# A change to a kernel

A Trainium2 kernel in raw Bass. Each change is traced through the code before it is run; then its result is given, and at the end why.

## The inputs

From the reference program:

~~~python
kernel_name = 'mk_seq_postln_d1_jaxref_r4_b1a3d0'
~~~

The reference program's inputs, by name, type and shape:

~~~text
L0_attn_x: float32 [4, 2048, 256]
L0_attn_norm_w: float32 [256]
L0_attn_in_proj_w: float32 [1024, 256]
L0_attn_out_proj_w: float32 [256, 512]
L0_attn_conv_w_f: float32 [512, 1, 4]
L0_attn_conv_b_f: float32 [512]
L0_attn_xproj_w_f: float32 [48, 512]
L0_attn_dtproj_w_f: float32 [512, 16]
L0_attn_dtproj_b_f: float32 [512]
L0_attn_A_log_f: float32 [512, 16]
L0_attn_D_f: float32 [512]
L0_attn_conv_w_b: float32 [512, 1, 4]
L0_attn_conv_b_b: float32 [512]
L0_attn_xproj_w_b: float32 [48, 512]
L0_attn_dtproj_w_b: float32 [512, 16]
L0_attn_dtproj_b_b: float32 [512]
L0_attn_A_log_b: float32 [512, 16]
L0_attn_D_b: float32 [512]
L0_ffn_gate_w: float32 [10, 256]
L0_ffn_gate_b: float32 [10]
L0_ffn_expert_w: float32 [8, 256, 256]
L0_ffn_expert_b: float32 [8, 256]
~~~

## The kernel

This version passes the check below. Parts that the changes do not touch are left out, as marked.

~~~python
import concourse.bass as bass
from concourse import mybir
from contextlib import ExitStack
B, L, DM = 4, 2048, 256
DI, NS, TAPS, RANK = 512, 16, 4, 16
P = 128
T = 512
NCH = B * L // T
CPB = L // T
CT = DI // P
TT = T // P
KC = DM // P
HALO = TAPS - 1
SEG = T + 2
NE, NR = 8, 10
EPS = 1e-5
EXP_AND_LOG = "natural_log_exp_and_others"
HUGE = 3.0e38
SERIES_A, SERIES_B, SERIES_C = 3 ** -0.5, -(3 ** 0.5) / 4, 13 / 16
LOG_MARGIN = 8e-8
ON_DVE = ()
# ... lines 22 to 30 stand in the diff
    return sum((m in ON_DVE) == on_dve for m in range(n))
def wait(eng, sem, value):
    if not isinstance(value, int) or value > 0:
        eng.wait_ge(sem, value)
def hold(eng, sem, value, spare):
    eng.wait_ge(sem, value)
    eng.sem_inc(spare, 1)
def rank_of_backward(i):
    return (i & (NCH - CPB)) + (CPB - 1 - (i & (CPB - 1)))
def mamba_moe(nc, x, in_w, out_w, norm_w, conv_w, conv_b, xproj_w, dt_w, dt_b, a_log, d_skip,
              gate_w, gate_b, expert_w, expert_b, out):
    fp32, bf16 = mybir.dt.float32, mybir.dt.bfloat16
    ALU, ACT, AX = mybir.AluOpType, mybir.ActivationFunctionType, mybir.AxisListType
    y_dram = [nc.dram_tensor(f"y_dir{d}", [NCH, P, CT * T], fp32, kind="Internal").ap() for d in (0, 1)]
    z_dram = nc.dram_tensor("silu_z", [NCH, P, CT * T], fp32, kind="Internal").ap()
    x_chunk = x.rearrange("(c t p) e -> c p t e", t=TT, p=P)
    out_chunk = out.rearrange("(c t p) e -> c p t e", t=TT, p=P)
    ctx = ExitStack()
    with ctx:
        def sem(name):
            return ctx.enter_context(nc.semaphore(name))
        with ExitStack() as one:
            def sb(name, shape, dt=fp32):
                return one.enter_context(nc.sbuf_tensor(name, shape, dt))
            def pb(name, shape):
                return one.enter_context(nc.psum_tensor(name, shape, fp32))
            ident = sb("ident", [P, P])
            w_in = sb("w_in", [P, KC, 2 * DI])
            w_x = sb("w_x", [P, 2, CT, P])
            w_dt = sb("w_dt", [RANK, 2, DI])
            taps = sb("taps", [P, 2, CT, TAPS])
            tap_diag = sb("tap_diag", [P, 2, CT, PE_TAPS, P])
            skip = sb("skip", [P, 2, CT])
            b_conv = sb("b_conv", [P, 2, CT])
            b_dt = sb("b_dt", [P, 2, CT])
            w_norm = sb("w_norm", [P, KC])
            neg_a = sb("neg_a", [P, 2, CT, NS])
            row_sel = sb("row_sel", [P, 32], bf16)
            limits = sb("limits", [P, 2, NCH + 1])
# ... lines 70 to 76 stand in the diff
            xi = sb("xi", [P, 2, CT, T + HALO])
# ... lines 78 to 84 stand in the diff
            series = sb("series", [P, CT, T])
# ... lines 86 to 92 stand in the diff
            ys = sb("ys", [P, CT, T])
            y_ps = pb("y_ps", [P, CT, T])
            b_ps = pb("b_ps", [P, T])
            c_ps = pb("c_ps", [P, T])
            work = [pb(f"work{k}", [P, T]) for k in (0, 1)]
            spare = sem("spare")
            s_small = sem("s_small")
            s_xproj = sem("s_xproj")
            s_ident = sem("s_ident")
            s_sel = sem("s_sel")
            s_zeroed = sem("s_zeroed")
            s_diags = sem("s_diags")
            s_aexp = sem("s_aexp")
            s_nega = sem("s_nega")
            s_xpad = sem("s_xpad")
            x_loaded = sem("x_loaded")
            sq_done = sem("sq_done")
            rstd_mid = sem("rstd_mid")
            rstd_done = sem("rstd_done")
            xn_done = sem("xn_done")
            xT_ready = sem("xT_ready")
            xT_taken = sem("xT_taken")
            xi_ready = sem("xi_ready")
            xi_taken = sem("xi_taken")
            conv_ready = sem("conv_ready")
            conv_taken = sem("conv_taken")
            halo_moved = sem("halo_moved")
            z_ready = sem("z_ready")
            z_taken = sem("z_taken")
            silu_done = sem("silu_done")
            sz_ready = sem("sz_ready")
            sz_stored = sem("sz_stored")
            xdbl_ready = sem("xdbl_ready")
            high_ready = sem("high_ready")
            dt_taken = sem("dt_taken")
            rest_ready = sem("rest_ready")
            mid_ready = sem("mid_ready")
            split_done = sem("split_done")
            pre_ready = sem("pre_ready")
            pre_taken = sem("pre_taken")
            e_ready = sem("e_ready")
            square_ready = sem("square_ready")
            series_ready = sem("series_ready")
            log_ready = sem("log_ready")
            soft_ready = sem("soft_ready")
            delta_ready = sem("delta_ready")
            dx_ready = sem("dx_ready")
            b_ready = sem("b_ready")
            c_ready = sem("c_ready")
            c_copied = sem("c_copied")
            decay_ready = sem("decay_ready")
            carry_in = sem("carry_in")
            drive_ready = sem("drive_ready")
            scan_done = sem("scan_done")
# ... lines 147 to 158 left out
            def carry_column(d):
                return 0 if d == 0 else SEG - 1
# ... lines 161 to 163 left out
                with eng.Fori(1, NCH) as i:
                    unit(i, 0, False)
                    unit(i, 1, False)
            def last_tap(d):
                return HALO if d == 0 else 0
            def tiles_at(slots, slot):
                return [m for m in range(CT) if slots[m] == slot]
            block = one.enter_context(nc.Block())
            @block.sync
            def _(sp):
                sp.dma_start(w_norm[:, :], norm_w).then_inc(s_small, 16)
                sp.dma_start(w_in[:, :, :], in_w.rearrange("(k p) e -> p k e", p=P)).then_inc(s_small, 16)
                sp.dma_start(xb[:, :, :], x_chunk[0, :, :, :]).then_inc(x_loaded, 16)
                for d in (0, 1):
                    sp.dma_start(taps[:, d, :, :], conv_w[d]).then_inc(s_small, 16)
                    sp.dma_start(b_conv[:, d, :], conv_b[d]).then_inc(s_small, 16)
                    sp.dma_start(skip[:, d, :], d_skip[d]).then_inc(s_small, 16)
                    sp.dma_start(b_dt[:, d, :], dt_b[d]).then_inc(s_small, 16)
                    sp.dma_start(neg_a[:, d, :, :], a_log[d]).then_inc(s_small, 16)
                sp.dma_start(w_dt[:, :, :], dt_w.rearrange("d r e -> r d e")).then_inc(s_small, 16)
                sp.wait_ge(s_xpad, 1)
                for d in (0, 1):
                    w = xproj_w[d].rearrange("(t p) e -> p t e", p=P)
                    sp.dma_start(w_x[:, d, :, 0:RANK], w[:, :, 0:RANK]).then_inc(s_xproj, 16)
                    for q in (1, 2, 3):
                        sp.dma_start(w_x[:, d, :, 32 * q:32 * q + 32], w[:, :, RANK:RANK + 2 * NS]).then_inc(s_xproj, 16)
                sp.wait_ge(xT_ready, 2)
                sp.dma_start(xb[:, :, :], x_chunk[rank_of_backward(0), :, :, :]).then_inc(x_loaded, 16)
                def unit(i, d, first):
                    u = 2 * i + d
                    j = (i + 1) % NCH if isinstance(i, int) else (i + 1) & (NCH - 1)
                    hold(sp, xT_ready, 2 * (u + 1) + 2, spare)
                    sp.dma_start(xb[:, :, :], x_chunk[j if d == 0 else rank_of_backward(j), :, :, :]).then_inc(x_loaded, 16)
                    if not first:
                        hold(sp, y_taken, u, spare)
                        c = i if d == 1 else rank_of_backward(i - 1)
                        sp.dma_start(y_dram[1 - d][c, :, :], ys[:, :, :].rearrange("p t n -> p (t n)")).then_inc(y_stored, 16)
                    if d == 1:
                        hold(sp, sz_ready, i + 2, spare)
                        sp.dma_start(z_dram[j, :, :], sz[:, :, :].rearrange("p t n -> p (t n)")).then_inc(sz_stored, 16)
                sp.wait_ge(sz_ready, 1)
                sp.dma_start(z_dram[0, :, :], sz[:, :, :].rearrange("p t n -> p (t n)")).then_inc(sz_stored, 16)
                run(sp, unit)
                sp.wait_ge(y_taken, 2 * NCH)
                sp.dma_start(y_dram[1][rank_of_backward(NCH - 1), :, :], ys[:, :, :].rearrange("p t n -> p (t n)")).then_inc(y_stored, 16)
                sp.wait_ge(y_stored, 16 * 2 * NCH)
                sp.wait_ge(sz_stored, 16 * (NCH + 1))
                sp.wait_ge(x_loaded, 16 * (2 * NCH + 2))
# ... lines 212 to 221 stand in the diff
                            last.then_inc(xT_ready, 1)
                    for m in tiles_at(XI_SLOT, slot):
                        if m == 0:
                            pe.wait_ge(xT_taken, 2 * p + 2)
                        if m >= 2:
                            pe.wait_ge(xi_taken, 4 * p + m - 1)
                        for k in range(KC):
                            last = nc.tensor.matmul(w[m % 2][:, :], w_in[:, k, m * P:(m + 1) * P], xnT[:, k, :],
                                                    start=(k == 0), stop=(k == KC - 1))
                        last.then_inc(xi_ready, 1)
                def project(slot, p, d, j):
                    q = XDBL
                    for m in tiles_at(CONV_SLOT, slot):
                        if m == 0:
                            pe.wait_ge(xi_taken, 4 * p + 4)
                        if m >= 2:
                            pe.wait_ge(conv_taken, 4 * p + m - 1)
                        for k in range(PE_TAPS):
                            at = k if d == 0 else HALO - k
                            last = nc.tensor.matmul(w[m % 2][:, :], tap_diag[:, d, m, k, :], xi[:, d, m, at:at + T],
                                                    start=(k == 0), stop=(k == PE_TAPS - 1))
# ... lines 243 to 249 stand in the diff
                            last = nc.tensor.matmul(w[m % 2][:, :], w_in[:, k, DI + m * P:DI + (m + 1) * P], xnT[:, k, :],
                                                    start=(k == 0), stop=(k == KC - 1))
# ... lines 252 to 259 stand in the diff
                    if slot in (q + 1, q + 2):
                        for m in (2 * (slot - q) - 2, 2 * (slot - q) - 1):
                            if m == 0:
                                pe.wait_ge(dt_taken, p + 1)
                            if m == 1:
                                pe.wait_ge(rest_ready, p + 1)
                            if m >= 2:
                                pe.wait_ge(pre_taken, 4 * p + m - 1)
                            last = nc.tensor.matmul(w[(m + 1) % 2][:, :], w_dt[:, d, m * P:(m + 1) * P], dt_in[:, :], start=True, stop=True)
                            last.then_inc(pre_ready, 1)
                def reduce(u, m):
                    if m in ON_DVE:
                        pe.wait_ge(hc_dve, N_DVE * u + before(m, True) + 1)
                    else:
                        pe.wait_ge(hc_pool, N_POOL * u + before(m, False) + 1)
                    for t in range(CT):
                        last = nc.tensor.matmul(y_ps[:, t, :], ident[:, :], state[:, m % RING, t, 1:T + 1], start=(m == 0), stop=(m == NS - 1))
                    last.then_inc(reduced, 1)
                def unit(i, d, first):
                    u = 2 * i + d
                    for n in range(NS):
                        wait(pe, drive_ready, 16 * u + n)
                        if n == 0:
                            pe.wait_ge(split_done, u + 1)
                        nc.tensor.matmul(b_ps[:, :], row_sel[:, n:n + 1].to_broadcast([P, P]), parts[:, d, :],
                                         start=True, stop=True).then_inc(b_ready, 1)
                        if (n - 1) in ON_DVE:
                            pe.wait_ge(hc_dve, N_DVE * u + before(n, True))
                        else:
                            wait(pe, c_copied, N_POOL * u + before(n, False))
                        nc.tensor.matmul(c_ps[:, :], row_sel[:, NS + n:NS + n + 1].to_broadcast([P, P]), parts[:, d, :],
                                         start=True, stop=True).then_inc(c_ready, 1)
                        if n < LAG and not first:
                            reduce(u - 1, NS - LAG + n)
                        if n == LAG:
                            wait(pe, y_taken, u)
# ... lines 296 to 313 stand in the diff
            @block.scalar
            def _(act):
                def front(slot, p, d):
                    if slot == 12:
                        for k in range(KC):
                            act.wait_ge(xT_ready, 2 * p + k + 1)
                            nc.scalar.activation(xnT[:, k, :], work[k][:, :], ACT.Copy, scale=w_norm[:, k:k + 1]).then_inc(xT_taken, 1)
                    for m in tiles_at(XI_SLOT, slot - 1):
                        act.wait_ge(xi_ready, 4 * p + m + 1)
                        if m == 0:
# ... lines 324 to 350 stand in the diff
                        nc.scalar.activation(parts[:, d, :], work[0][:, :], ACT.Copy).then_inc(high_ready, 1)
                        nc.scalar.activation(dt_in[:, :], work[0][0:RANK, :], ACT.Copy).then_inc(dt_taken, 1)
                    if slot in (q + 2, q + 3):
                        for m in (2 * (slot - q) - 4, 2 * (slot - q) - 3):
                            act.wait_ge(pre_ready, 4 * p + m + 1)
                            if m == 0:
                                wait(act, series_ready, p)
                            nc.scalar.activation(ebuf[:, m, :], work[(m + 1) % 2][:, :], ACT.Abs, bias=b_dt[:, d, m:m + 1])
                            nc.scalar.activation(delta[:, d, m, :], work[(m + 1) % 2][:, :], ACT.Relu, bias=b_dt[:, d, m:m + 1]).then_inc(pre_taken, 1)
                    if slot == q + 3:
                        act.wait_ge(pre_taken, 4 * p + 4)
# ... lines 362 to 381 stand in the diff
                            else:
                                act.wait_ge(carry_pool, N_POOL * (u - 2) + before(n, False) + 1)
                        if not (first and n < RING):
                            act.wait_ge(reduced, 16 * u + n - RING + 1)
                        nc.scalar.activation(state[:, n % RING, :, carry_column(d)], carry[:, d, n, :], ACT.Copy).then_inc(carry_in, 1)
                        if n not in ON_DVE:
                            c = N_POOL * u + before(n, False)
                            act.wait_ge(c_ready, 16 * u + n + 1)
# ... lines 390 to 396 stand in the diff
                            for t in range(CT):
                                last = nc.scalar.activation(ys[:, t, :], xc[:, d, t, :], ACT.Copy, scale=skip[:, d, t:t + 1])
                            last.then_inc(skip_made, 1)
                        front(n, u + 2, d)
                        project(n, u + 1, 1 - d, i + d)
                act.wait_ge(s_small, 16 * SMALL)
                nc.scalar.preload_act_table_set(EXP_AND_LOG)
                nc.scalar.activation(neg_a[:, :, :, :], neg_a[:, :, :, :], ACT.Exp).then_inc(s_aexp, 1)
                act.wait_ge(s_nega, 1)
                act.wait_ge(s_zeroed, 6)
                normalise(0)
                for slot in range(NS + 1):
                    front(slot, 0, 0)
                for slot in range(NS):
                    project(slot, 0, 0, 0)
# ... lines 412 to 417 stand in the diff
                def normalise(p):
                    dve.wait_ge(rstd_done, p + 1)
                    for t in range(TT):
                        last = nc.vector.tensor_scalar(xb[:, t, :], xb[:, t, :], rstd[:, t:t + 1], None, ALU.mult)
                    last.then_inc(xn_done, 1)
                def project(slot, p, d, j):
                    q = XDBL
                    for m in tiles_at(CONV_SLOT, slot):
                        dve.wait_ge(conv_ready, 4 * p + m + 1)
                        if m == 0:
                            wait(dve, skip_made, p - 1)
# ... lines 429 to 447 stand in the diff
                                                       op0=ALU.add, op1=ALU.mult).then_inc(series_ready, 1)
                    if slot == q + 6:
                        dve.wait_ge(series_ready, p + 1)
                        dve.wait_ge(log_ready, p + 1)
                        nc.vector.scalar_tensor_tensor(out=series[:, :, :], in0=ys[:, :, :], scalar=LOG_MARGIN, in1=series[:, :, :],
                                                       op0=ALU.add, op1=ALU.min).then_inc(soft_ready, 1)
                    if slot == q + 7:
                        dve.wait_ge(soft_ready, p + 1)
                        nc.vector.tensor_tensor(out=delta[:, d, :, :], in0=delta[:, d, :, :], in1=series[:, :, :], op=ALU.add).then_inc(delta_ready, 1)
                def take_y(u):
                    dve.wait_ge(reduced, 16 * u)
                    dve.wait_ge(skip_made, u)
                    nc.vector.tensor_tensor(out=ys[:, :, :], in0=ys[:, :, :], in1=y_ps[:, :, :], op=ALU.add).then_inc(y_taken, 1)
# ... lines 461 to 468 stand in the diff
                        if not (first and n < RING):
# ... lines 470 to 480 stand in the diff
                            dve.wait_ge(scan_done, 16 * u + n + 1)
                            dve.wait_ge(c_ready, 16 * u + n + 1)
                            if n == ON_DVE[0]:
                                dve.wait_ge(limit_set, u + 1)
                            nc.vector.tensor_scalar(carry[:, d, n, :], state[:, n % RING, :, last_column(d)],
                                                    limit_now[:, d, 0:1], limit_now[:, d, 1:2], ALU.min, ALU.max).then_inc(carry_dve, 1)
                            dve.wait_ge(carry_dve, N_DVE * u + before(n, True) + 1)
                            nc.vector.tensor_tensor(out=state[:, n % RING, :, 1:T + 1], in0=state[:, n % RING, :, 1:T + 1],
                                                    in1=c_ps[:, :].unsqueeze(1).to_broadcast([P, CT, T]), op=ALU.mult).then_inc(hc_dve, 1)
# ... lines 490 to 496 stand in the diff
                dve.wait_ge(s_small, 16 * SMALL)
                for d in (0, 1):
                    for t in range(CT):
                        for k in range(PE_TAPS):
                            last = nc.vector.tensor_scalar(tap_diag[:, d, t, k, :], ident[:, :], taps[:, d, t, k:k + 1], None, ALU.mult)
                last.then_inc(s_diags, 1)
                dve.wait_ge(s_aexp, 1)
                nc.vector.tensor_scalar(neg_a[:, :, :, :], neg_a[:, :, :, :], -1.0, None, ALU.mult).then_inc(s_nega, 1)
                dve.wait_ge(s_zeroed, 6)
                nc.vector.tensor_copy(limit_now[:, 0, :], limits[:, :, 0]).then_inc(limit_set, 1)
                normalise(0)
                for slot in range(NS):
                    project(slot, 0, 0, 0)
                normalise(1)
                run(dve, unit)
                take_y(2 * NCH)
            @block.gpsimd
            def _(pool):
                def normalise(p):
                    hold(pool, sq_done, p + 1, spare)
                    nc.gpsimd.tensor_scalar(rstd[:, :], sq[:, :], 1.0 / DM, EPS, ALU.mult, ALU.add).then_inc(rstd_mid, 1)
                    pool.wait_ge(rstd_mid, p + 1)
                    nc.gpsimd.tensor_tensor(out=rstd[:, :], in0=rstd[:, :], in1=half_power[:, :], op=ALU.pow).then_inc(rstd_done, 1)
                def project(slot, p, d, j):
                    q = XDBL
                    if slot == q + 8:
                        pool.wait_ge(delta_ready, p + 1)
                        nc.gpsimd.tensor_tensor(out=dx[:, d, :, :], in0=delta[:, d, :, :], in1=xc[:, d, :, :], op=ALU.mult).then_inc(dx_ready, 1)
                def unit(i, d, first):
                    u = 2 * i + d
                    pool.wait_ge(limit_set, u + 1)
                    for n in range(NS):
                        project(n, u + 1, 1 - d, i + d)
                        if n not in ON_DVE:
                            c = N_POOL * u + before(n, False)
                            hold(pool, scan_done, 16 * u + n + 1, spare)
                            nc.gpsimd.tensor_scalar(carry[:, d, n, :], state[:, n % RING, :, last_column(d)],
                                                    limit_now[:, d, 0:1], limit_now[:, d, 1:2], ALU.min, ALU.max).then_inc(carry_pool, 1)
                            pool.wait_ge(c_copied, c + 1)
# ... lines 536 to 542 stand in the diff
                nc.gpsimd.memset(row_sel[:, :], 0.0).then_inc(s_sel, 1)
                nc.gpsimd.memset(decay[:, :, :, :], 0.0).then_inc(s_zeroed, 1)
                nc.gpsimd.memset(state[:, :, :, :], 0.0).then_inc(s_zeroed, 1)
                nc.gpsimd.memset(xi[:, :, :, :], 0.0).then_inc(s_zeroed, 1)
                nc.gpsimd.memset(carry[:, :, :, :], 0.0).then_inc(s_zeroed, 1)
                nc.gpsimd.memset(half_power[:, :], -0.5)
                nc.gpsimd.memset(series_b[:, :], SERIES_B)
                nc.gpsimd.memset(limits[:, 0, :], HUGE)
                nc.gpsimd.memset(limits[:, 1, :], -HUGE).then_inc(s_zeroed, 1)
                pool.wait_ge(s_zeroed, 5)
                nc.gpsimd.memset(limits[:, :, CPB - 1:NCH:CPB], 0.0).then_inc(s_zeroed, 1)
                pool.wait_ge(s_ident, 1)
                nc.gpsimd.affine_select(out=ident[:, :], in_=ident[:, :], compare_op=ALU.not_equal, fill=1.0,
                                        base=0, pattern=[[-1, P]], channel_multiplier=1).then_inc(s_ident, 1)
                for q in (1, 2, 3):
                    pool.wait_ge(s_sel, q)
                    nc.gpsimd.affine_select(out=row_sel[:, :], in_=row_sel[:, :], compare_op=ALU.not_equal, fill=1.0,
                                            base=-32 * q, pattern=[[-1, 32]], channel_multiplier=1).then_inc(s_sel, 1)
                normalise(0)
                for slot in range(NS):
                    project(slot, 0, 0, 0)
                normalise(1)
                run(pool, unit)
        experts(nc, sem, x_chunk, out_chunk, y_dram, z_dram, out_w, gate_w, gate_b, expert_w, expert_b)
def experts(nc, sem, x_chunk, out_chunk, y_dram, z_dram, out_w, gate_w, gate_b, expert_w, expert_b):
    fp32 = mybir.dt.float32
    ALU, ACT, AX = mybir.AluOpType, mybir.ActivationFunctionType, mybir.AxisListType
    EP = NE // 2
    ITEMS = TT * EP + TT // 2
    ADDS = TT * NE + TT // 2
    BIAS_ITEM = 2 * EP
    BANKS = 3
    assert ITEMS % BANKS == 0
    LINKS = 23
    def adds_until(m):
        half, rest = divmod(m, ITEMS // 2)
        return half * (ADDS // 2) + (ADDS // 2 if rest == BIAS_ITEM else 2 * (rest + 1))
    with ExitStack() as two:
        def sb(name, shape, dt=fp32):
            return two.enter_context(nc.sbuf_tensor(name, shape, dt))
        def pb(name, shape):
            return two.enter_context(nc.psum_tensor(name, shape, fp32))
        ident = sb("ident2", [P, P])
        w_out = sb("w_out", [P, CT, DM])
        w_gate = sb("w_gate", [P, KC, NR])
        b_gate = sb("b_gate", [P, NR])
        w_exp = sb("w_exp", [P, KC, NE * DM])
        b_exp = sb("b_exp", [NE, DM])
        first_key = sb("first_key", [P, TT, NR])
        half_power = sb("half_power2", [P, TT])
        yf = sb("yf", [P, 2, CT, T])
        yb = sb("yb", [P, 2, CT, T])
        sz = sb("sz2", [P, 2, CT, T])
        xr = sb("xr", [P, 2, TT, DM])
        v = sb("v", [P, 2, TT, DM])
        result = sb("result", [P, 2, TT, DM])
        x1T = sb("x1T", [P, 2, KC, T])
        stats = sb("stats", [P, 2, TT, 6])
        mv = sb("mv", [P, 2, TT, 2])
        rs = sb("rs", [P, 2, TT])
        lg = sb("lg", [P, TT, NR])
        pr = sb("pr", [P, TT, NR])
        left = sb("left", [P, TT, NR])
        key = sb("key", [P, TT, NR])
        hot1 = sb("hot1", [P, TT, NR])
        hot2 = sb("hot2", [P, TT, NR])
        red = sb("red", [P, 8, TT])
        cw = sb("cw", [P, 2, TT, NR])
# ... lines 611 to 646 left out
        def exists(c, ahead):
            return not isinstance(c, int) or c + ahead < NCH
        def loads_of(c, slot):
            return 64 * ((c - slot) // 2 + 1) if isinstance(c, int) else 32 * (c - slot) + 64
        block = two.enter_context(nc.Block())
        @block.sync
        def _(sp):
            for slot in (0, 1):
                sp.sem_inc(result_free[slot], 16)
            def load(c, slot):
                for dst, src in ((yf, y_dram[0]), (yb, y_dram[1]), (sz, z_dram)):
# ... lines 658 to 665 left out
            for e in range(NE):
                sp.dma_start(w_exp[:, :, e * DM:(e + 1) * DM], expert_w[e].rearrange("(k p) e -> p k e", p=P)).then_inc(w_loaded, 16)
# ... lines 668 to 679 left out
        def _(pool):
            def gate(c, slot):
# ... lines 682 to 684 left out
                nc.gpsimd.tensor_tensor(out=yf[:, slot, :, :], in0=yf[:, slot, :, :], in1=sz[:, slot, :, :], op=ALU.mult).then_inc(gated, 1)
# ... lines 686 to 708 left out
        def _(pe):
            def project(c, slot):
                pe.wait_ge(gated, c + 1)
                wait(pe, v_ready, 2 * c)
                for t in range(TT):
                    for k in range(CT):
                        last = nc.tensor.matmul(pO[t // 2][:, (t % 2) * DM:(t % 2 + 1) * DM], yf[:, slot, k, t * P:(t + 1) * P], w_out[:, k, :],
                                                start=(k == 0), stop=(k == CT - 1))
                    if t % 2:
                        last.then_inc(proj_ready, 1)
            def transpose(c, slot):
                pe.wait_ge(norm_ready[0], c + 1)
                wait(pe, cwT_taken, c)
                for k in range(KC):
                    for t in range(TT):
                        last = nc.tensor.transpose(pT[k][:, t * P:(t + 1) * P], v[:, slot, t, k * P:(k + 1) * P], ident[:, :])
                    last.then_inc(x1T_ready, 1)
            def router(c, slot):
                pe.wait_ge(x1T_taken, 2 * c + 2)
                for t in range(TT):
# ... lines 729 to 732 left out
            def free(c, m):
                if m >= BANKS:
                    pe.wait_ge(added, ADDS * c + adds_until(m - BANKS))
                elif not (isinstance(c, int) and c == 0):
                    pe.wait_ge(added, ADDS * (c - 1) + adds_until(m - BANKS + ITEMS))
            def pairs(c, slot, t, which=range(EP)):
                for e in which:
                    m = (t // 2) * (ITEMS // 2) + (t % 2) * EP + e
                    free(c, m)
                    for k in range(KC):
                        last = nc.tensor.matmul(pE[m % BANKS][:, :], x1T[:, slot, k, t * P:(t + 1) * P], w_exp[:, k, e * 2 * DM:(e + 1) * 2 * DM],
                                                start=(k == 0), stop=(k == KC - 1))
                    last.then_inc(item_ready, 1)
            def biases(c, half):
# ... lines 747 to 749 left out
                for t in (0, 1):
                    at = (2 * half + t) * P
                    last = nc.tensor.matmul(pE[m % BANKS][:, t * DM:(t + 1) * DM], cwT[:, at:at + P], b_exp[:, :], start=True, stop=True)
                last.then_inc(item_ready, 1)
            def body(c, slot):
# ... lines 755 to 759 left out
                for t in range(TT):
# ... lines 761 to 779 left out
        def _(act):
            def head(c, slot):
# ... lines 782 to 785 left out
                nc.scalar.activation(pr[:, :, :], lg[:, :, :], ACT.Exp).then_inc(pr_ready, 1)
            def body(c, slot):
                act.wait_ge(cwT_ready, c + 1)
                wait(act, item_ready, ITEMS * c)
# ... lines 790 to 795 left out
        def _(dve):
            def residual(c, slot):
                for k in (0, 1):
                    dve.wait_ge(proj_ready, 2 * c + k + 1)
                    if k == 0 and not (isinstance(c, int) and c < 2):
                        dve.wait_ge(norm_ready[1], c - 1)
                    nc.vector.scalar_tensor_tensor(out=v[:, slot, 2 * k:2 * k + 2, :], in0=xr[:, slot, 2 * k:2 * k + 2, :], scalar=4.0,
                                                   in1=pO[k][:, :].rearrange("p (t e) -> p t e", e=DM), op0=ALU.mult, op1=ALU.add).then_inc(v_ready, 1)
                dve.wait_ge(v_ready, 2 * c + 2)
            def moments(k, c, slot):
                for t in range(TT):
# ... lines 807 to 809 left out
                for t in range(TT):
                    last = nc.vector.bn_aggr(mv[:, k, t, :], stats[:, k, t, :])
                last.then_inc(mv_ready[k], 1)
            def norm(k, c, slot, dst):
# ... lines 814 to 816 left out
                for t in range(TT):
                    last = nc.vector.tensor_scalar(dst[:, slot, t, :], v[:, slot, t, :], mv[:, k, t, 0:1], rs[:, k, t:t + 1], ALU.subtract, ALU.mult)
                last.then_inc(norm_ready[k], 1)
            def over(col):
                return red[:, col, :].unsqueeze(2).to_broadcast([P, TT, NR])
            def logits(c):
                dve.wait_ge(gate_ready, c + 1)
                nc.vector.tensor_tensor(out=lg[:, :, :], in0=pG[:, 0:TT * NR].rearrange("p (t e) -> p t e", e=NR),
                                        in1=b_gate[:, :].unsqueeze(1).to_broadcast([P, TT, NR]), op=ALU.add).then_inc(router_step, 1)
# ... lines 826 to 828 left out
                nc.vector.tensor_tensor(out=lg[:, :, :], in0=lg[:, :, :], in1=over(0), op=ALU.subtract).then_inc(lg_ready, 1)
# ... lines 830 to 872 left out
            def add_pairs(c, slot, t, which=range(EP)):
                for e in range(2 * which[0], 2 * which[-1] + 2):
# ... lines 875 to 879 left out
                    nc.vector.scalar_tensor_tensor(out=v[:, slot, t, :], in0=pE[m % BANKS][:, (e % 2) * DM:(e % 2 + 1) * DM],
                                                   scalar=cw[:, slot, t, e:e + 1], in1=v[:, slot, t, :], op0=ALU.mult, op1=ALU.add).then_inc(added, 1)
            def add_biases(c, slot, half):
# ... lines 883 to 886 left out
                nc.vector.tensor_tensor(out=both, in0=both, in1=pE[m % BANKS][:, :].rearrange("p (t e) -> p t e", e=DM), op=ALU.add).then_inc(added, 1)
# ... lines 888 to 918 left out
def kernel(**inputs):
# ... lines 920 to 926 left out
    arrays = {
        "x": np.ascontiguousarray(a["x"].reshape(B * L, DM)),
# ... lines 929 to 945 left out
    out = nc.dram_tensor("out", (B * L, DM), mybir.dt.float32, kind="ExternalOutput").ap()
    mamba_moe(nc, out=out, **aps)
    r = launch(nc, [{f"in_{k}": v for k, v in arrays.items()}], core_ids=[0])
    return r.results[0]["out"].reshape(B, L, DM)
~~~

## The check

Each version is built for the chip and then run in the instruction-level simulator with its race detector on. The run must end, and the outputs must be finite and agree with the reference within bounds. A version can fail by a data race, a semaphore race, a deadlock, NaN or inf, wrong values, a read of memory that it has not written, or a refusal by the build. The simulator fills memory that was never written with NaN and refuses most reads of bytes that still belong to an earlier tile.

## Change 1, to the kernel above

~~~diff
--- before.py
+++ after.py
@@ -22,9 +22,11 @@
 PE_TAPS = TAPS - 1
 RING = 4
 CONV_SLOT = (0, 1, 2, 3)
-Z_SLOT = (4, 4, 5, 5)
-XDBL = 7
+Z_SLOT = (8, 8, 9, 9)
+XDBL = 5
 XI_SLOT = (12, 13, 14, 14)
+DECAYS = 4
+AHEAD = 2
 LAG = 3
 N_DVE, N_POOL = len(ON_DVE), NS - len(ON_DVE)
 def before(n, on_dve):
@@ -70,7 +72,6 @@
             limit_now = sb("limit_now", [P, 2, 2])
             half_power = sb("half_power", [P, TT])
             xb = sb("xb", [P, TT, DM])
-            junk = sb("junk", [P, TT, DM])
             sq = sb("sq", [P, TT])
             rstd = sb("rstd", [P, TT])
             xnT = sb("xnT", [P, KC, T])
@@ -78,7 +79,6 @@
             xc = sb("xc", [P, 2, CT, T])
             sz = sb("sz", [P, CT, T])
             parts = sb("parts", [P, 2, T], bf16)
-            part_f = sb("part_f", [P, T])
             part_m = sb("part_m", [P, T], bf16)
             dt_in = sb("dt_in", [RANK, T])
             ebuf = sb("ebuf", [P, CT, T])
@@ -86,7 +86,7 @@
             series_b = sb("series_b", [P, 1])
             delta = sb("delta", [P, 2, CT, T])
             dx = sb("dx", [P, 2, CT, T])
-            decay = sb("decay", [P, 2, CT, SEG])
+            decay = sb("decay", [P, DECAYS, CT, SEG])
             state = sb("state", [P, RING, CT, SEG])
             c_sb = sb("c_sb", [P, 2, T])
             carry = sb("carry", [P, 2, NS, CT])
@@ -212,10 +212,11 @@
             @block.tensor
             def _(pe):
                 w = work
-                def front(slot, p, d):
+                def front(slot, p, d, z_tiles):
                     if slot == 11:
                         pe.wait_ge(xn_done, p + 1)
                         wait(pe, pre_taken, 4 * p)
+                        wait(pe, z_taken, z_tiles)
                         for k in range(KC):
                             for t in range(TT):
                                 last = nc.tensor.transpose(w[k][:, t * P:(t + 1) * P], xb[:, t, k * P:(k + 1) * P], ident[:, :])
@@ -243,7 +244,7 @@
                         last.then_inc(conv_ready, 1)
                     for m in tiles_at(Z_SLOT, slot) if d == 0 else ():
                         if m < 2:
-                            pe.wait_ge(conv_taken, 4 * p + 3 + m)
+                            pe.wait_ge(pre_taken, 4 * p + 4 - m)
                         else:
                             pe.wait_ge(z_taken, 4 * j + m - 1)
                         for k in range(KC):
@@ -252,8 +253,6 @@
                         last.then_inc(z_ready, 1)
                     if slot == q:
                         pe.wait_ge(silu_done, p + 1)
-                        if d == 0:
-                            pe.wait_ge(z_taken, 4 * j + 4)
                         for m in range(CT):
                             last = nc.tensor.matmul(w[0][:, :], w_x[:, d, m, :], xc[:, d, m, :], start=(m == 0), stop=(m == CT - 1))
                         last.then_inc(xdbl_ready, 1)
@@ -296,18 +295,18 @@
                         if n >= LAG:
                             reduce(u, n - LAG)
                         project(n, u + 1, 1 - d, i + d)
-                        front(n, u + 2, d)
+                        front(n, u + 2, d, 4 * (i + d + 1))
                 pe.wait_ge(s_ident, 2)
                 pe.wait_ge(s_small, 16 * SMALL)
                 pe.wait_ge(s_diags, 1)
                 pe.wait_ge(s_xproj, 16 * 8)
                 pe.wait_ge(s_sel, 4)
                 for slot in range(NS + 1):
-                    front(slot, 0, 0)
+                    front(slot, 0, 0, 0)
                 for slot in range(NS):
                     project(slot, 0, 0, 0)
                 for slot in range(NS + 1):
-                    front(slot, 1, 1)
+                    front(slot, 1, 1, 4)
                 run(pe, unit)
                 for m in range(NS - LAG, NS):
                     reduce(2 * NCH - 1, m)
@@ -324,27 +323,30 @@
                             wait(act, halo_moved, p - 1)
                         at = HALO if d == 0 else 0
                         nc.scalar.activation(xi[:, d, m, at:at + T], work[m % 2][:, :], ACT.Copy).then_inc(xi_taken, 1)
+                squares = series[:, 0:2, :].rearrange("p a (b e) -> p (a b) e", e=DM)
                 def normalise(p):
                     act.wait_ge(x_loaded, 16 * (p + 1))
                     wait(act, xn_done, p)
+                    wait(act, split_done, p)
                     for t in range(TT):
-                        last = nc.scalar.activation(junk[:, t, :], xb[:, t, :], ACT.Square, accum_out=sq[:, t:t + 1])
+                        last = nc.scalar.activation(squares[:, t, :], xb[:, t, :], ACT.Square, accum_out=sq[:, t:t + 1])
                     last.then_inc(sq_done, 1)
                 def project(slot, p, d, j):
                     q = XDBL
+                    if slot == q:
+                        act.wait_ge(conv_taken, 4 * p + 4)
+                        for m in range(CT):
+                            last = nc.scalar.activation(xc[:, d, m, :], xc[:, d, m, :], ACT.Silu, bias=b_conv[:, d, m:m + 1])
+                        last.then_inc(silu_done, 1)
+                        nc.scalar.preload_act_table_set(EXP_AND_LOG)
                     for m in tiles_at(Z_SLOT, slot - 1) if d == 0 else ():
                         act.wait_ge(z_ready, 4 * j + m + 1)
                         if m == 0:
                             wait(act, sz_stored, 16 * j)
                         nc.scalar.activation(sz[:, m, :], work[m % 2][:, :], ACT.Copy).then_inc(z_taken, 1)
-                    if slot == q - 1:
-                        act.wait_ge(conv_taken, 4 * p + 4)
-                        for m in range(CT):
-                            last = nc.scalar.activation(xc[:, d, m, :], xc[:, d, m, :], ACT.Silu, bias=b_conv[:, d, m:m + 1])
-                        last.then_inc(silu_done, 1)
-                        if d == 0:
-                            act.wait_ge(z_taken, 4 * j + 4)
-                            nc.scalar.activation(sz[:, :, :], sz[:, :, :], ACT.Silu).then_inc(sz_ready, 1)
+                    if slot == Z_SLOT[CT - 1] + 1 and d == 0:
+                        act.wait_ge(z_taken, 4 * j + 4)
+                        nc.scalar.activation(sz[:, :, :], sz[:, :, :], ACT.Silu).then_inc(sz_ready, 1)
                         nc.scalar.preload_act_table_set(EXP_AND_LOG)
                     if slot == q + 1:
                         act.wait_ge(xdbl_ready, p + 1)
@@ -362,20 +364,27 @@
                         nc.scalar.activation(ebuf[:, :, :], ebuf[:, :, :], ACT.Exp, scale=-1.0).then_inc(e_ready, 1)
                     if slot == q + 4:
                         act.wait_ge(e_ready, p + 1)
-                        wait(act, delta_ready, p)
+                        act.wait_ge(split_done, p + 1)
+                        act.wait_ge(sq_done, p + 1 if isinstance(p, int) and p == 0 else p + 2)
                         nc.scalar.activation(series[:, :, :], ebuf[:, :, :], ACT.Square, scale=SERIES_A, bias=series_b[:, 0:1]).then_inc(square_ready, 1)
                     if slot == q + 5:
                         wait(act, y_stored, 16 * (p - 1))
                         nc.scalar.activation(ys[:, :, :], ebuf[:, :, :], ACT.Ln, bias=1.0).then_inc(log_ready, 1)
+                def make_decay(u, d, m, first):
+                    if m == 0:
+                        act.wait_ge(delta_ready, u + 1)
+                    if not (first and m < DECAYS):
+                        act.wait_ge(scan_done, 16 * u + m - DECAYS + 1)
+                    for t in range(CT):
+                        last = nc.scalar.activation(decay[:, m % DECAYS, t, 1:T + 1], delta[:, d, t, :], ACT.Exp, scale=neg_a[:, d, t, m:m + 1])
+                    last.then_inc(decay_ready, 1)
                 def unit(i, d, first):
                     u = 2 * i + d
                     for n in range(NS):
-                        if n == 0:
-                            act.wait_ge(delta_ready, u + 1)
-                        wait(act, scan_done, 16 * u + n - 1)
-                        for t in range(CT):
-                            last = nc.scalar.activation(decay[:, n % 2, t, 1:T + 1], delta[:, d, t, :], ACT.Exp, scale=neg_a[:, d, t, n:n + 1])
-                        last.then_inc(decay_ready, 1)
+                        if n < NS - AHEAD:
+                            make_decay(u, d, n + AHEAD, first)
+                        else:
+                            make_decay(u + 1, 1 - d, n + AHEAD - NS, False)
                         if not (isinstance(i, int) and i == 0):
                             if n in ON_DVE:
                                 act.wait_ge(carry_dve, N_DVE * (u - 2) + before(n, True) + 1)
@@ -390,7 +399,7 @@
                             if not (first and before(n, False) < 2):
                                 act.wait_ge(hc_pool, c - 1)
                             nc.scalar.activation(c_sb[:, before(n, False) % 2, :], c_ps[:, :], ACT.Copy).then_inc(c_copied, 1)
-                        if n == 8:
+                        if n == 7:
                             normalise(u + 2)
                         if n == NS - 1:
                             act.wait_ge(soft_ready, u + 2)
@@ -412,6 +421,8 @@
                 normalise(1)
                 for slot in range(NS + 1):
                     front(slot, 1, 1)
+                for m in range(AHEAD):
+                    make_decay(0, 0, m, True)
                 run(act, unit)
             @block.vector
             def _(dve):
@@ -429,19 +440,20 @@
                             wait(dve, dx_ready, p - 1)
                         nc.vector.scalar_tensor_tensor(out=xc[:, d, m, :], in0=xi[:, d, m, last_tap(d):last_tap(d) + T], scalar=taps[:, d, m, TAPS - 1:TAPS],
                                                        in1=work[m % 2][:, :], op0=ALU.mult, op1=ALU.add).then_inc(conv_taken, 1)
-                    if slot == 6:
+                    if slot == 4:
                         dve.wait_ge(conv_taken, 4 * p + 4)
                         src, dst = (T, 0) if d == 0 else (0, T)
                         nc.vector.tensor_scalar(xi[:, d, :, dst:dst + HALO], xi[:, d, :, src:src + HALO],
                                                 limits[:, 0, bass.ds(j, 1)], limits[:, 1, bass.ds(j, 1)], ALU.min, ALU.max).then_inc(halo_moved, 1)
                     if slot == q + 1:
                         dve.wait_ge(high_ready, p + 1)
-                        nc.vector.tensor_tensor(out=part_f[64:128, :], in0=work[0][64:128, :], in1=parts[64:128, d, :], op=ALU.subtract).then_inc(rest_ready, 1)
+                        wait(dve, delta_ready, p)
+                        nc.vector.tensor_tensor(out=series[64:128, 0, :], in0=work[0][64:128, :], in1=parts[64:128, d, :], op=ALU.subtract).then_inc(rest_ready, 1)
                         dve.wait_ge(rest_ready, p + 1)
-                        nc.vector.tensor_copy(parts[64:96, d, :], part_f[64:96, :])
-                        nc.vector.tensor_copy(part_m[96:128, :], part_f[96:128, :]).then_inc(mid_ready, 1)
+                        nc.vector.tensor_copy(parts[64:96, d, :], series[64:96, 0, :])
+                        nc.vector.tensor_copy(part_m[96:128, :], series[96:128, 0, :]).then_inc(mid_ready, 1)
                         dve.wait_ge(mid_ready, p + 1)
-                        nc.vector.tensor_tensor(out=parts[96:128, d, :], in0=part_f[96:128, :], in1=part_m[96:128, :], op=ALU.subtract).then_inc(split_done, 1)
+                        nc.vector.tensor_tensor(out=parts[96:128, d, :], in0=series[96:128, 0, :], in1=part_m[96:128, :], op=ALU.subtract).then_inc(split_done, 1)
                     if slot == q + 5:
                         dve.wait_ge(square_ready, p + 1)
                         nc.vector.scalar_tensor_tensor(out=series[:, :, :], in0=series[:, :, :], scalar=SERIES_C, in1=ebuf[:, :, :],
@@ -461,8 +473,6 @@
                 def unit(i, d, first):
                     u = 2 * i + d
                     for n in range(NS):
-                        if n == LAG and not first:
-                            take_y(u)
                         if n == 0:
                             dve.wait_ge(dx_ready, u + 1)
                         dve.wait_ge(b_ready, 16 * u + n + 1)
@@ -470,11 +480,13 @@
                             dve.wait_ge(reduced, 16 * u + n - RING + 1)
                         nc.vector.tensor_tensor(out=state[:, n % RING, :, 1:T + 1], in0=dx[:, d, :, :],
                                                 in1=b_ps[:, :].unsqueeze(1).to_broadcast([P, CT, T]), op=ALU.mult).then_inc(drive_ready, 1)
+                        if n == LAG - 1 and not first:
+                            take_y(u)
                         dve.wait_ge(drive_ready, 16 * u + n + 1)
                         dve.wait_ge(decay_ready, 16 * u + n + 1)
                         dve.wait_ge(carry_in, 16 * u + n + 1)
                         step = slice(None, None, 1 if d == 0 else -1)
-                        a = decay[:, n % 2, :, :].rearrange("p t n -> p (t n)")[:, step]
+                        a = decay[:, n % DECAYS, :, :].rearrange("p t n -> p (t n)")[:, step]
                         b = state[:, n % RING, :, :].rearrange("p t n -> p (t n)")[:, step]
                         nc.vector.tensor_tensor_scan(b, a, b, 0.0, ALU.mult, ALU.add).then_inc(scan_done, 1)
                         if n in ON_DVE:
@@ -490,7 +502,7 @@
                         if n == 4:
                             dve.wait_ge(carry_pool, N_POOL * u + 1)
                             nc.vector.tensor_copy(limit_now[:, 1 - d, :], limits[:, :, bass.ds(i + d, 1)].rearrange("p a o -> p (a o)")).then_inc(limit_set, 1)
-                        if n == 10:
+                        if n == 9:
                             normalise(u + 2)
                         project(n, u + 1, 1 - d, i + d)
                 dve.wait_ge(s_ident, 2)
@@ -536,7 +548,7 @@
                             pool.wait_ge(carry_pool, c + 1)
                             nc.gpsimd.tensor_tensor(out=state[:, n % RING, :, 1:T + 1], in0=state[:, n % RING, :, 1:T + 1],
                                                     in1=c_sb[:, before(n, False) % 2, :].unsqueeze(1).to_broadcast([P, CT, T]), op=ALU.mult).then_inc(hc_pool, 1)
-                        if n == 9:
+                        if n == 8:
                             normalise(u + 2)
                 nc.gpsimd.memset(w_x[:, :, :, :], 0.0).then_inc(s_xpad, 1)
                 nc.gpsimd.memset(ident[:, :], 0.0).then_inc(s_ident, 1)
~~~

### Trace

1. Hunks in order.
 - Constants: `Z_SLOT` (4,4,5,5) to (8,8,9,9), `XDBL` 7 to 5, new `DECAYS = 4`, `AHEAD = 2`.
 - Tensors: `junk` and `part_f` go, `decay` grows from 2 to 4 slots.
 - PE: `front` takes `z_tiles` and waits on `z_taken`. z tiles 0 and 1 wait on `pre_taken`. The x_dbl matmul drops its `z_taken` wait. Call sites follow.
 - ACT: `normalise` writes its unwanted squares into `squares`, a view of `series[:, 0:2, :]`, and waits on `split_done`. SiLU moves to slot 5 and SiLU of z to slot 10. The series square drops `delta_ready` and adds `split_done` and `sq_done`. `make_decay` runs two items ahead. `normalise` moves to n = 7 and two decays are made before `run`.
 - DVE: halo at slot 4, the split goes through `series[64:128, 0, :]`, `take_y` at n = 2, `decay` indexed by 4, `normalise` at n = 9.
 - Pool: `normalise` at n = 8.

2. Space, bytes per partition.
 - ident 512, w_in 8192, w_x 4096, w_dt 4096, taps 128, tap_diag 12288, skip/b_conv/b_dt 96, w_norm 8, neg_a 512, row_sel 64, limits 136, limit_now and half_power 32: 30160.
 - xb 4096, sq and rstd 32, xnT 4096, xi 16480, xc 16384, sz 8192: 79440.
 - parts 2048, part_m 1024, dt_in 2048, ebuf 8192, series 8192, series_b 4: 100948.
 - delta 16384, dx 16384, decay 4·4·514·4 = 32896, state 32896, c_sb 4096, carry 512, ys 8192: 212308.
 The Trainium skill's SBUF page gives about 208 KiB usable, about 212,800. That leaves about 500 bytes, and rounding the small tensors to 32 bytes adds about 140. It fits narrowly.

3. Do the two `work` banks stay exclusive? Conv tiles use w0, w1, w0, w1. x_dbl at slot 5 uses w0 after `silu_done`, which follows `conv_taken` 4p+4. Pre m=0 takes w1 after `dt_taken`, m=1 takes w0 after `rest_ready`, and m=2 and 3 wait for `pre_taken` 4p+1 and 4p+2. z m=0 on w0 waits for 4p+4 (pre m=3 sat on w0). z m=1 on w1 waits for 4p+3 (pre m=2 sat on w1). z m=2 and 3 wait for `z_taken` 4j+1 and 4j+2. Every reuse is covered.

4. Transposes at slot 11 reuse both banks. `z_tiles` is 4(i+d+1). With d = 1 the z of chunk i+1 has just run, for a total of 4(i+2), equal to the argument. With d = 0 the total is 4(i+1), again equal. The prologue values 0 and 4 match as well.

5. `decay` ring. `make_decay` for item m waits `scan_done, 16 * u + m - DECAYS + 1`. In unit 0, m = 4 waits for 1, the scan of item 0, which used slot 0. At n = 14 it makes item 0 of u+1 and waits 16(u+1)-3 = 16u+13, the scan of item 12, also slot 0. Pad columns of all four slots are zeroed by the memset of `decay` behind `s_zeroed` 6. `delta` for u+1 is guarded by `delta_ready` at m = 0. The ring holds.

6. Progress. ACT n = 14 needs `delta_ready` u+2, which DVE gives in slot 12. DVE there needs the decay of item 12, made at ACT n = 10. ACT n = 7 needs `split_done` u+2, given by DVE slot 6 after ACT slot 6. `take_y` at n = 2 needs the reduce that PE issues in its n = 2, after `b_ready` for that item. PE n = 3 then waits for `y_taken`. No cycle appears.

7. `series` in a steady unit u. The split of p = u+1 in slot 6 waits `delta_ready` p, so the earlier series has been consumed. `normalise(u + 2)` at n = 7 waits `split_done` u+2, that same split. The series square in slot 9 waits `sq_done` p+2 = u+3, that same normalise. DVE then uses `series` in slots 10 to 12. The next ACT squares come at n = 7 of unit u+1, and ACT has met `delta_ready` u+2 at n = 14 before them. The steady order is complete.

8. `series` in the prologue. ACT order: `normalise(0)`, `front`, `project(slot, 0, 0, 0)` for all slots, then at once `normalise(1)`. Does anything stop `normalise(1)` from overwriting a `series` that DVE still uses? In `project` with p = 0, slot 9 writes `series` and increments `square_ready`. Slot 10 issues Ln into `ys`, with its `y_stored` wait at a negative value and so skipped. Slots 11 to 15 have no ACT work in `project`, except that the d = 0 SiLU of z sits at slot 10.

9. Waits of `normalise(1)`: `x_loaded` ≥ 32, `xn_done` ≥ 1, `split_done` ≥ 1. The second x load was issued after `xT_ready` 2, during the first `front`. `xn_done` 1 came from DVE `normalise(0)`. `split_done` 1 came from DVE slot 6, already required by the square at slot 9. All three are earlier than the DVE series work of slots 10, 11 and 12.

10. DVE meanwhile: slot 10 reads and writes all of `series` after `square_ready` 1. Slot 11 waits for `series_ready` and `log_ready` and updates it again (`soft_ready`). Slot 12 reads it into `delta` (`delta_ready`). ACT never waits for `series_ready`, `soft_ready` or `delta_ready` before its first `squares[:, t, :]` write. The `delta_ready` 1 wait in `make_decay(0, 0, 0, True)` comes after `normalise(1)` and the second `front`.

11. Could timing hide it? Slot 11 cannot start until Ln has finished. After Ln, ACT has only slot 10's remaining work and then squares into rows 0 and 1 of `series`, while DVE still has slot 11 and slot 12 over 2048 elements each. Even if the times missed each other, no semaphore orders the pair. The previous version sent these squares to the separate `junk`.

12. Weighing: the banks, the ring, the z counts and the progress order hold, and space fits by a few hundred bytes. The prologue's `normalise(1)` writing `series[:, 0:2, :]` against DVE's series arithmetic for unit 0 is unordered on every schedule. It could also corrupt `delta`, but the race detector should meet the conflicting access first. The forecast is a data race on `series` between ACT and DVE.

Verdict before the run: it fails with a data race (chance of passing: 4 in 100).

### Result

The version failed with a data race.

~~~text
RaceCondition: Single-core race (core 0)
WRITE(series) without proper synchronization with prior op WRITE(series) which is DVE instruction #40, but this WRITE is only synchronized with DVE instructions through #39.
Prior Instruction I-2503 : DVE TensorScalarPtr wait:S[square_ready]>=1 out=[dt.float32@series_set:[[2048, 128], [1, 2048]]] in=[dt.float32@series_set:[[2048, 128], [1, 2048]], 0.8125, dt.float32@ebuf_set:[[2048, 128], [1, 2048]]] op0=AluOpType.add reverse0=False op1=AluOpType.mult reverse1=False apply_transpose=False is_tensor_scalar_addr=False is_scalar_tensor_tensor=True is_tensor_tensor_scan=False negate_second_output=False  update:S[series_ready]++1
Current Instruction I-1277 : ACT Activation wait:S[split_done]>=1 out=[dt.float32@series_set:[[2048, 128], [1, 256]], dt.float32@sq_set:[[4, 128], [1, 1]]] in=[dt.float32@xb_set:[[1024, 128], [1, 256]], 0, 1, 0] func=ActivationFunctionType.Square 
~~~

## Why change 1 failed

Another version passed the same check. Against the failing version:

~~~diff
--- before.py
+++ after.py
@@ -418,6 +418,7 @@
                     front(slot, 0, 0)
                 for slot in range(NS):
                     project(slot, 0, 0, 0)
+                act.wait_ge(delta_ready, 1)
                 normalise(1)
                 for slot in range(NS + 1):
                     front(slot, 1, 1)
~~~

The diff removes `junk` and makes ACT's `normalise` write its squares into `squares`, a view of `series[:, 0:2, :]`. In the prologue ACT runs `project(slot, 0, 0, 0)` and then `normalise(1)`. The waits of that call are `x_loaded` 32, `xn_done` 1 and `split_done` 1. All of them can be met before DVE finishes its unit 0 work on `series`, which is the in-place update at `slot == q + 5` (`series_ready`), the one at `q + 6` (`soft_ready`) and the read at `q + 7` (`delta_ready`). The message names the first of these, I-2503, against the ACT Square I-1277, and says that ACT is synchronized with DVE only through #39. The `split_done` wait covers the split, not the later series arithmetic.

The added `act.wait_ge(delta_ready, 1)` before `normalise(1)` cures it, because `delta_ready` 1 is incremented by DVE's last read of `series` for unit 0, and the two updates are waited for ahead of that read. In the steady loop the `delta_ready` wait in `make_decay` at n = 14 already precedes the next `normalise`.

A chip would be exposed too (not run): the Trainium skill's overview says that engines run in parallel, synchronize only through semaphores, and that unsynced access to the same memory is a real hazard. The squares could replace values that go into `delta`.

The trace in hindsight. The forecast was right, and for the true cause. Steps 8 to 10 decided it: the ACT order `project(slot, 0, 0, 0)` then `normalise(1)`, its three waits, and the DVE work on `series` in slots 10 to 12. Step 11's "Slot 11 cannot start until Ln has finished" matches `dve.wait_ge(log_ready, p + 1)`. The message names the slot 10 write, the earliest of the pairs that the trace listed.

One small false step. Step 11 says that after Ln "ACT has only slot 10's remaining work". In the printed `project` the z copies and the SiLU of z stand before the Ln at `slot == q + 5`, so nothing of slot 10 remains after it and ACT goes straight to `normalise(1)`. This does not change the finding. Step 6 holds: "ACT n = 7 needs `split_done` u+2, given by DVE slot 6 after ACT slot 6" is sound, and "PE n = 3 then waits for `y_taken`" fits `if n == LAG`. The passing version settles the doubts about space and progress in the simulator. Step 2's total takes shapes of printed lines only.

To carry over. When a scratch tensor is folded into a buffer that another engine works on, check the new write against that engine's last read in the prologue calls as well as in the loop, since a wait that orders the loop may come after the prologue's write.
